# Edge-attention pass: the rescaling exponent's subtraction moves from the Vector engine to GpSimd, with its mask applied as the activation bias

A Trainium2 kernel in raw Bass, reviewed for correctness before it was run.

## The reference

~~~python
import numpy as np
import jax
import jax.numpy as jnp
def _softmax(x, axis=-1):
    return jax.nn.softmax(x, axis=axis)
def _gelu(x):
    return jax.nn.gelu(x, approximate=True)
def _silu(x):
    return jax.nn.silu(x)
def _sigmoid(x):
    return jax.nn.sigmoid(x)
def _layernorm(x, axis=-1, eps=1e-05):
    m = jnp.mean(x, axis=axis, keepdims=True)
    v = jnp.var(x, axis=axis, keepdims=True)
    return (x - m) / jnp.sqrt(v + eps)
def _scatter_add(tgt, idx, src, axis=0):
    return tgt.at[idx].add(src)
def _segment_sum(src, seg, n):
    return jax.ops.segment_sum(src, seg, n)
kernel_name = 'mk_gnn_resnorm_d4_gnn_r16_f676d5'
def setup_inputs(seed: int=0):
    np.random.seed(seed)
    _w = jnp.asarray
    def _rec_inputs():
        import jax
        import jax.numpy as jnp
        _gk = jax.random.key(seed)
        x = -0.0009044 + 1 * jax.random.normal(jax.random.fold_in(_gk, 1), (6250, 16), jnp.float32)
        src = jax.random.randint(jax.random.fold_in(_gk, 2), (200000,), 0, 6250, jnp.int32)
        dst = jnp.minimum((6250 * jax.random.uniform(jax.random.fold_in(_gk, 3), (200000,)) ** 2.0).astype(jnp.int32), 99999)
        _o = jnp.argsort(dst, stable=True)
        src = src[_o]
        dst = dst[_o]
        edge_attr_16 = -3.57403e-05 + 0.999761 * jax.random.normal(jax.random.fold_in(_gk, 12), (200000, 16), jnp.float32)
        edge_weight = -0.000107899 + 1.00008 * jax.random.normal(jax.random.fold_in(_gk, 14), (200000,), jnp.float32)
        edge_weight1 = jax.random.uniform(jax.random.fold_in(_gk, 15), (200000, 1), jnp.float32, 0.0, 1)
        return (x, src, dst, edge_attr_16, edge_weight, edge_weight1)
    x, src, dst, edge_attr_16, edge_weight, edge_weight1 = _rec_inputs()
    def _L0_gnn_setup():
        import jax, jax.numpy as jnp
        import numpy as np
        N_NODES = 6250
        N_EDGES = 200000
        D_FEAT = 16
        key = jax.random.key(seed)
        k1, k2, k3, k4 = jax.random.split(key, 4)
        x = jax.random.normal(k1, (N_NODES, D_FEAT), dtype=jnp.float32)
        edge_weight = jax.random.normal(k2, (N_EDGES,), dtype=jnp.float32)
        src = jax.random.randint(k3, (N_EDGES,), 0, N_NODES, dtype=jnp.int64)
        dst = jax.random.randint(k4, (N_EDGES,), 0, N_NODES, dtype=jnp.int64)
        return {'x': x, 'edge_weight': edge_weight, 'src': src, 'dst': dst}
    _L0_gnn_all = _L0_gnn_setup()
    _L0_gnn_in = {k: v for k, v in _L0_gnn_all.items() if k in ()}
    del _L0_gnn_all
    def _L1_gnn_setup():
        import jax, jax.numpy as jnp
        import numpy as np
        N_NODES = 1875
        N_EDGES = 18750
        IN_FEATS = 16
        OUT_FEATS = 16
        EDGE_DIM = 16
        key = jax.random.key(seed)
        ks = jax.random.split(key, 8)
        feat = jax.random.normal(ks[0], (N_NODES, IN_FEATS), dtype=jnp.float32)
        efeat = jax.random.normal(ks[1], (N_EDGES, EDGE_DIM), dtype=jnp.float32)
        W_msg = jax.random.normal(ks[2], (EDGE_DIM, IN_FEATS * OUT_FEATS), dtype=jnp.float32) * 0.1
        b_msg = jnp.zeros((IN_FEATS * OUT_FEATS,), dtype=jnp.float32)
        W_attn = jax.random.normal(ks[3], (EDGE_DIM, IN_FEATS * OUT_FEATS), dtype=jnp.float32) * 0.1
        b_attn = jnp.zeros((IN_FEATS * OUT_FEATS,), dtype=jnp.float32)
        src = jax.random.randint(ks[4], (N_EDGES,), 0, N_NODES, dtype=jnp.int32)
        dst = jax.random.randint(ks[5], (N_EDGES,), 0, N_NODES, dtype=jnp.int32)
        return {'feat': feat, 'efeat': efeat, 'W_msg': W_msg, 'b_msg': b_msg, 'W_attn': W_attn, 'b_attn': b_attn, 'src': src, 'dst': dst}
    _L1_gnn_all = _L1_gnn_setup()
    _L1_gnn_in = {k: v for k, v in _L1_gnn_all.items() if k in ('W_msg', 'b_msg', 'W_attn', 'b_attn')}
    del _L1_gnn_all
    def _L2_gnn_setup():
        import jax, jax.numpy as jnp
        import numpy as np
        N_NODES = 12500
        N_RAND_EDGES = 400000
        D = 16
        key = jax.random.key(seed)
        k1, k2, k3, k4, k5, k6 = jax.random.split(key, 6)
        inputs = jax.random.normal(k1, (N_NODES, D), dtype=jnp.float32)
        src_r = jax.random.randint(k2, (N_RAND_EDGES,), 0, N_NODES, dtype=jnp.int32)
        dst_r = jax.random.randint(k3, (N_RAND_EDGES,), 0, N_NODES, dtype=jnp.int32)
        loop = jnp.arange(N_NODES, dtype=jnp.int32)
        src = jnp.concatenate([src_r, loop])
        dst = jnp.concatenate([dst_r, loop])
        E = src.shape[0]
        timestamp = jax.random.uniform(k4, (E, 1), dtype=jnp.float32)
        W = jax.random.normal(k5, (D, D), dtype=jnp.float32) * (1.0 / np.sqrt(D))
        b = jax.random.normal(k6, (D,), dtype=jnp.float32) * 0.01
        return {'inputs': inputs, 'timestamp': timestamp, 'W': W, 'b': b, 'src': src, 'dst': dst}
    _L2_gnn_all = _L2_gnn_setup()
    _L2_gnn_in = {k: v for k, v in _L2_gnn_all.items() if k in ('W', 'b')}
    del _L2_gnn_all
    def _L3_gnn_setup():
        import jax, jax.numpy as jnp
        import numpy as np
        N_NODES = 12500
        N_EDGES = 200000
        F_IN = 16
        N_CLASSES = 16
        def _gin_conv(x, src, dst, eps, wa, ba, wb, bb, n_nodes):
            agg = jax.ops.segment_sum(x[src], dst, num_segments=n_nodes)
            h = (1.0 + eps) * x + agg
            h = jax.nn.relu(h @ wa + ba) @ wb + bb
            return h
        key = jax.random.key(seed)
        ks = jax.random.split(key, 8)
        s = 1.0 / np.sqrt(F_IN)
        return {'x': jax.random.normal(ks[0], (N_NODES, F_IN), dtype=jnp.float32), 'edge_index': jax.random.randint(ks[1], (2, N_EDGES), 0, N_NODES, dtype=jnp.int32), 'eps1': jnp.zeros((), dtype=jnp.float32), 'w1a': jax.random.normal(ks[2], (F_IN, 16), dtype=jnp.float32) * s, 'b1a': jnp.zeros((16,), dtype=jnp.float32), 'w1b': jax.random.normal(ks[3], (16, 16), dtype=jnp.float32) * 0.25, 'b1b': jnp.zeros((16,), dtype=jnp.float32), 'eps2': jnp.zeros((), dtype=jnp.float32), 'w2a': jax.random.normal(ks[4], (16, N_CLASSES), dtype=jnp.float32) * 0.25, 'b2a': jnp.zeros((N_CLASSES,), dtype=jnp.float32), 'w2b': jax.random.normal(ks[5], (N_CLASSES, N_CLASSES), dtype=jnp.float32) * 0.25, 'b2b': jnp.zeros((N_CLASSES,), dtype=jnp.float32)}
    _L3_gnn_all = _L3_gnn_setup()
    _L3_gnn_in = {k: v for k, v in _L3_gnn_all.items() if k in ('eps1', 'w1a', 'b1a', 'w1b', 'b1b', 'eps2', 'w2a', 'b2a', 'w2b', 'b2b')}
    del _L3_gnn_all
    return {'x': x, 'src': src, 'dst': dst, 'edge_attr_16': edge_attr_16, 'edge_weight': edge_weight, 'edge_weight1': edge_weight1, 'L1_gnn_W_msg': _L1_gnn_in['W_msg'], 'L1_gnn_b_msg': _L1_gnn_in['b_msg'], 'L1_gnn_W_attn': _L1_gnn_in['W_attn'], 'L1_gnn_b_attn': _L1_gnn_in['b_attn'], 'L2_gnn_W': _L2_gnn_in['W'], 'L2_gnn_b': _L2_gnn_in['b'], 'L3_gnn_eps1': _L3_gnn_in['eps1'], 'L3_gnn_w1a': _L3_gnn_in['w1a'], 'L3_gnn_b1a': _L3_gnn_in['b1a'], 'L3_gnn_w1b': _L3_gnn_in['w1b'], 'L3_gnn_b1b': _L3_gnn_in['b1b'], 'L3_gnn_eps2': _L3_gnn_in['eps2'], 'L3_gnn_w2a': _L3_gnn_in['w2a'], 'L3_gnn_b2a': _L3_gnn_in['b2a'], 'L3_gnn_w2b': _L3_gnn_in['w2b'], 'L3_gnn_b2b': _L3_gnn_in['b2b']}
def reference(x, src, dst, edge_attr_16, edge_weight, edge_weight1, L1_gnn_W_msg, L1_gnn_b_msg, L1_gnn_W_attn, L1_gnn_b_attn, L2_gnn_W, L2_gnn_b, L3_gnn_eps1, L3_gnn_w1a, L3_gnn_b1a, L3_gnn_w1b, L3_gnn_b1b, L3_gnn_eps2, L3_gnn_w2a, L3_gnn_b2a, L3_gnn_w2b, L3_gnn_b2b):
    import jax
    import jax.numpy as jnp
    def _L0_gnn_ref(x, edge_weight, src, dst):
        import jax, jax.numpy as jnp
        import numpy as np
        N_NODES = 6250
        N_EDGES = 200000
        D_FEAT = 16
        m = jnp.tanh(x[src] * edge_weight[:, None])
        return jax.ops.segment_sum(m, dst, num_segments=x.shape[0])
    def _L1_gnn_ref(feat, efeat, W_msg, b_msg, W_attn, b_attn, src, dst):
        import jax, jax.numpy as jnp
        import numpy as np
        N_NODES = 1875
        N_EDGES = 18750
        IN_FEATS = 16
        OUT_FEATS = 16
        EDGE_DIM = 16
        N, in_f = feat.shape
        E = efeat.shape[0]
        w_m = (efeat @ W_msg + b_msg).reshape(E, in_f, -1)
        w_a = (efeat @ W_attn + b_attn).reshape(E, in_f, -1)
        h_src = feat[src][:, :, None]
        e1 = w_m * h_src
        e2 = w_a * h_src
        seg_max = jax.ops.segment_max(e2, dst, num_segments=N)
        ex = jnp.exp(e2 - seg_max[dst])
        denom = jax.ops.segment_sum(ex, dst, num_segments=N)
        attn = ex / denom[dst]
        ft = jax.ops.segment_sum(e1 * attn, dst, num_segments=N)
        return ft.sum(axis=1)
    def _L2_gnn_ref(inputs, timestamp, W, b, src, dst):
        import jax, jax.numpy as jnp
        import numpy as np
        N_NODES = 12500
        N_RAND_EDGES = 400000
        D = 16
        msg = inputs[src] * timestamp
        h = jax.ops.segment_max(msg, dst, num_segments=inputs.shape[0])
        return h @ W.T + b
    def _L3_gnn_ref(x, edge_index, eps1, w1a, b1a, w1b, b1b, eps2, w2a, b2a, w2b, b2b):
        import jax, jax.numpy as jnp
        import numpy as np
        N_NODES = 12500
        N_EDGES = 200000
        F_IN = 16
        N_CLASSES = 16
        def _gin_conv(x, src, dst, eps, wa, ba, wb, bb, n_nodes):
            agg = jax.ops.segment_sum(x[src], dst, num_segments=n_nodes)
            h = (1.0 + eps) * x + agg
            h = jax.nn.relu(h @ wa + ba) @ wb + bb
            return h
        src, dst = (edge_index[0], edge_index[1])
        n = x.shape[0]
        h = jax.nn.relu(_gin_conv(x, src, dst, eps1, w1a, b1a, w1b, b1b, n))
        h = _gin_conv(h, src, dst, eps2, w2a, b2a, w2b, b2b, n)
        return jax.nn.log_softmax(h, axis=1)
    edge_index = jnp.stack([src, dst])
    x = _layernorm(x + _L0_gnn_ref(x, edge_weight, src, dst), axis=-1)
    x = _layernorm(x + _L1_gnn_ref(x, edge_attr_16, L1_gnn_W_msg, L1_gnn_b_msg, L1_gnn_W_attn, L1_gnn_b_attn, src, dst), axis=-1)
    x = _layernorm(x + _L2_gnn_ref(x, edge_weight1, L2_gnn_W, L2_gnn_b, src, dst), axis=-1)
    x = _layernorm(x + _L3_gnn_ref(x, edge_index, L3_gnn_eps1, L3_gnn_w1a, L3_gnn_b1a, L3_gnn_w1b, L3_gnn_b1b, L3_gnn_eps2, L3_gnn_w2a, L3_gnn_b2a, L3_gnn_w2b, L3_gnn_b2b), axis=-1)
    return x
_drawn_inputs = setup_inputs
def setup_inputs(seed=0):
    import zlib
    import numpy as np
    out = dict(_drawn_inputs(seed))
    spreads = {'L1_gnn_b_msg': (0.0, 0.435),
     'L1_gnn_b_attn': (0.0, 0.418),
     'L3_gnn_b1a': (0.0, 0.8),
     'L3_gnn_b1b': (0.0, 0.8),
     'L3_gnn_b2a': (0.0, 0.8),
     'L3_gnn_b2b': (0.0, 0.8)}
    factors = {'edge_attr_16': 4.527, 'edge_weight1': 6.697, 'L2_gnn_b': 8.0}
    for name, (base, spread) in spreads.items():
        noise = np.random.default_rng([zlib.crc32(name.encode()), seed]).standard_normal(out[name].shape)
        drawn = base * np.exp(spread * noise) if base else spread * noise
        out[name] = jnp.asarray(drawn.astype(out[name].dtype))
    for name, factor in factors.items():
        out[name] = (out[name] * factor).astype(out[name].dtype)
    return out
~~~

## The kernel before

This version passed the check below.

Parts that the change does not touch are left out, as marked.

~~~python
import concourse.bass as bass
from concourse import mybir
from contextlib import ExitStack
P = 128
N, E, D = 6250, 200000, 16
U = 28
R = 18
OWN = 12
A = U - R
G = 4
K = -(-E // (P * 2 * U)) * 2 * U
NB = -(-(N + 1) // P)
NN = P * NB
NG = K // U
AG = K // G
SL = (NB + 1) // 2
NS = 2 * SL
DD = D * D
TW = 2 * DD
BIG = 1e38
OOB = float(1 << 20)
POISON = 1e30
TINY = 1e-30
EPS = 1e-5
DC = 7
Q = 7
QW = Q * D
DW = DC * D
NCH = NB // DC
PB = 4
F = D + 1
FROM = (0, 6, 10)
NEW = (0, 6, 12, D)
CF = 6
CW = CF * F
HG = G // 2
NEXP = 3
assert NB % 2 == 1 and SL < NG // 2 and NB % DC == 0 and K % (2 * G) == 0 and NG % 2 == 0 and 2 * G == 8
CONT, BOTH, CONT_NEG, BOTH_NEG = range(4)
assert NB == Q * Q and PB * QW <= 512 and OWN == 3 * PB and (R - OWN) % 2 == 0 and R - OWN <= 2 * PB and K % DW == 0
FP = mybir.dt.float32
BF = mybir.dt.bfloat16
HF = mybir.dt.float16
I32 = mybir.dt.int32
ALU = mybir.AluOpType
ACT = mybir.ActivationFunctionType
AX = mybir.AxisListType
def gnn_program(nc, x, src_in, dst_in, ew_in, ew1_in, ef_in, att_w, ident, dense_w, biases, eps, out):
    es = ExitStack()
    def sb(name, shape, dt=FP):
        return es.enter_context(nc.sbuf_tensor(name, shape, dt))
    def sem(name):
        return es.enter_context(nc.semaphore(name))
    def ring(name):
        return [sem(f"{name}_{i}") for i in range(2)]
    def dram(name, shape):
        return nc.dram_tensor(name, shape, FP).ap()
    with es:
# ... lines 59 to 62 left out
        quot_tab = nc.dram_tensor("quot_tab", (K, P), HF).ap()
        src = nc.dram_tensor("src_sorted", (P, K), I32).ap()
        dst = nc.dram_tensor("dst_sorted", (P + 2, K), I32).ap()
# ... lines 66 to 117 left out
        wsb = sb("wsb", [P, 3, CF * 2 * D])
        aring = sb("aring", [P, 2, 2, G])
        raw = sb("raw", [P, R * P + R * QW])
        wide_buf = sb("wide_buf", [P, Q * R * P // 2])
        amax_room = sb("amax_room", [P, 2 * DC * DD])
        amax = amax_room[:, 0:2 * G * DD].rearrange("p (a g c) -> p a g c", a=2, g=G)
        spare = sb("spare", [P, (DC - 1) * DD])
        smax = spare[:, 0:G * DD].rearrange("p (g c) -> p g c", g=G)
        egap = spare[:, G * DD:(G + 1) * DD]
        vT = spare[:, 0:NCH * P].rearrange("p (c q) -> p c q", q=P)
        diag = spare[:, NCH * P:(NCH + 3) * P].rearrange("p (a q) -> p a q", q=P)
# ... lines 129 to 149 left out
        SW = DC * 2 * DD
# ... lines 151 to 161 left out
        bd = sb("bd", [P, 5, DW])
        bias = sb("bias", [P, 5, D])
        epsb = sb("epsb", [P, 2])
        st1 = sb("st1", [P, NB])
# ... lines 166 to 168 left out
        ps = es.enter_context(nc.psum_tensor("ps", [P, 8, 512], FP))
# ... lines 170 to 173 left out
        SH = (R - OWN) // 2
# ... lines 175 to 203 left out
        s_rows = sem("s_rows")
        s_pidx = ring("s_pidx")
        s_slice = ring("s_slice")
        s_pool = sem("s_pool")
        s_sp = sem("s_sp")
# ... lines 209 to 211 left out
        s_tail = sem("s_tail")
        s_turn = sem("s_turn")
        s_car = sem("s_car")
        s_back = sem("s_back")
        s_lead = sem("s_lead")
        s_att = [sem(f"s_att{i}") for i in range(NCH)]
        s_attu = sem("s_attu")
        s_feat = sem("s_feat")
        s_feats = sem("s_feats")
        s_din = sem("s_din")
        s_dtr = sem("s_dtr")
        s_dcp = sem("s_dcp")
        s_dmm = sem("s_dmm")
        s_asked = sem("s_asked")
        s_acted = sem("s_acted")
        s_ln = sem("s_ln")
        s_out = sem("s_out")
        s_sidx = sem("s_sidx")
        s_wts = sem("s_wts")
        s_share = sem("s_share")
        NARROW = ("idx", "quot", "hot", "pick", "read", "got", "mul", "act", "run", "put")
        narrow = {k: ring(f"n_{k}") for k in NARROW}
        a_idx = ring("a_idx")
        a_ef = ring("a_ef")
        a_got = ring("a_got")
        a_z = ring("a_z")
        a_tr = ring("a_tr")
        a_trs = ring("a_trs")
        a_mm = ring("a_mm")
        a_d = ring("a_d")
        a_exp = ring("a_exp")
        a_w = ring("a_w")
        a_sum = ring("a_sum")
        a_gap = ring("a_gap")
        a_ring = ring("a_ring")
        a_keep = ring("a_keep")
        a_put = ring("a_put")
        a_top = sem("a_top")
        HALF = NG // 2
        AHALF = AG // 2
        block = es.enter_context(nc.Block())
        @block.sync
        def _(sp):
            def narrow_pass(n):
                q, done = narrow, n * HALF
                table = run_tab[n].rearrange("(p k) c -> p (k c)", p=P)
                def load_quot(g, s):
                    sp.dma_start(quot[:, s, :], quot_tab.rearrange("k q -> (k q)")[bass.ds((g * U + A) * P, R * P)]
                                 .partition_broadcast(P)).then_inc(q["quot"][s], 16)
                def round_(j, more_first, more_second):
                    for s in range(2):
                        sp.wait_ge(q["run"][s], done + j + 1)
                        sp.sem_inc(s_sp, 1)
                        sp.dma_start(table[:, bass.ds((2 * j + s) * (U * D), U * D)],
                                     run[:, s].rearrange("p u c -> p (u c)")).then_inc(q["put"][s], 16)
                        if (more_first, more_second)[s]:
                            sp.wait_ge(q["hot"][1 - s], done + j + 1 + s)
                            sp.sem_inc(s_sp, 1)
                            load_quot(2 * j + 3 + s, 1 - s)
                if n < 2:
                    sp.dma_start(wts, (ew, ew1)[n]).then_inc(s_wts, 16)
                if n == 0:
                    sp.dma_start(sidx[:], src).then_inc(s_sidx, 16)
                    sp.wait_ge(s_quots, 16)
                for s in range(2):
                    load_quot(s, s)
                sp.wait_ge(q["hot"][0], done + 1)
                load_quot(2, 0)
                with sp.Fori(0, HALF - 2) as j:
# ... lines 281 to 287 left out
            def attention_moves(features):
# ... lines 289 to 303 left out
                def put_top(j, s):
                    sp.wait_ge(a_d[s], 2 * j + 2)
                    sp.sem_inc(s_sp, 1)
                    sp.dma_start(tops[:, bass.ds((2 * j + s) * DD, DD)], smax[:, 0, :]).then_inc(a_top, 16)
                def round_(j, more):
                    for s in range(2):
# ... lines 310 to 317 left out
                put_top(0, 0)
                with sp.Fori(0, AHALF - 2) as j:
                    round_(j, True)
                round_(AHALF - 2, False)
                put_states(AHALF - 1, 0)
                put_top(AHALF - 1, 1)
                put_states(AHALF - 1, 1)
            def sort():
                with sp.Fori(1, P + 1) as r:
# ... lines 327 to 366 left out
            sp.wait_ge(s_out, 16)
        @block.gpsimd
        def _(pool):
            def rows_at(ap):
                return bass.IndirectOffsetOnAxis(ap=ap, axis=0)
            def gather(dest, table, idx):
                return pool.indirect_dma_start(dest, None, table, rows_at(idx))
            def scatter(table, idx, source, **kw):
                return pool.indirect_dma_start(table, rows_at(idx), source, None, **kw)
            def narrow_pass(n, table):
                q, done = narrow, n * HALF
# ... lines 378 to 392 left out
                            gather(slices[:, s, :], dst, pring[:, s:s + 1]).then_inc(s_slice[s], 16)
                if n == 0:
                    round_(0, True, True)
                    with pool.Fori(1, SL) as j:
                        round_(j, False, True)
                    with pool.Fori(SL, HALF) as j:
                        round_(j, False, False)
                else:
                    with pool.Fori(0, HALF) as j:
                        round_(j, False, False)
                if n == 0:
                    pool.wait_ge(s_idxr, 1)
                for s in range(2):
                    pool.wait_ge(q["put"][s], 16 * (done + HALF))
                fixes = 2 * n if n == 0 else 2 * n + 5
                gather(lead[:], run_tab[n], fidx[:, 0:1]).then_inc(s_fixed, 16)
                pool.wait_ge(s_lead, n + (1 if n == 0 else 2))
                scatter(run_tab[n], fidx[:, 0:1], lead2[:]).then_inc(s_fixed, 16)
                pool.wait_ge(s_fixed, 16 * (fixes + 2))
                for b in range(NB):
                    gather(got[:, b, :], run_tab[n], endi[:, b:b + 1]).then_inc(s_node[n], 16)
            def attention():
                def fetch(j, s, first):
                    pool.wait_ge(a_idx[s], 16 * (j + 1))
                    if not first:
                        pool.wait_ge(a_z[s], j)
                    pool.sem_inc(s_pool, 1)
                    for k in range(G):
                        gather(hsrc[:, s, k, :], feat[1], aidx[:, s, k:k + 1]).then_inc(a_got[s], 16)
                def outer(j, s, first):
                    pool.wait_ge(a_ef[s], 16 * (j + 1))
                    pool.wait_ge(a_got[s], (j + 1) * (16 * G))
                    if not first:
                        pool.wait_ge(a_tr[s], j * G)
                        pool.wait_ge(a_gap[s], j)
                    nc.gpsimd.tensor_tensor(z[:, s].rearrange("p g (i f) -> p g i f", f=F),
                                            efs[:, s].rearrange("p (g f) -> p g f", f=F).unsqueeze(2).to_broadcast([P, G, D, F]),
                                            hsrc[:, s].unsqueeze(3).to_broadcast([P, G, D, F]), ALU.mult).then_inc(a_z[s], 1)
                fetch(0, 0, True)
                fetch(0, 1, True)
                outer(0, 0, True)
                fetch(1, 0, False)
                outer(0, 1, True)
                fetch(1, 1, False)
                with pool.Fori(1, AHALF - 1) as j:
                    for s in range(2):
                        outer(j, s, False)
                        fetch(j + 1, s, False)
                for s in range(2):
                    outer(AHALF - 1, s, False)
                for s in range(2):
                    pool.wait_ge(a_put[s], 32 * AHALF)
                pool.wait_ge(a_top, 16 * AG)
                pool.wait_ge(s_tail, 2)
                for t in range(2):
                    gather(st[:, 0, 0, t * DD:(t + 1) * DD], state_tab[t], fidx[:, 0:1]).then_inc(s_fixed, 16)
                gather(smax[:, 0, :], top_tab, fidx[:, 1:2]).then_inc(s_fixed, 16)
                pool.wait_ge(s_lead, 2)
                for t in range(2):
                    scatter(state_tab[t], fidx[:, 0:1], st[:, 0, 1, t * DD:(t + 1) * DD]).then_inc(s_fixed, 16)
                pool.wait_ge(s_fixed, 16 * 7)
                for c in range(NCH):
                    if c >= len(nodes):
                        pool.wait_ge(s_attu, c - len(nodes) + 1)
                        pool.sem_inc(s_pool, 1)
                    for b in range(DC):
                        for t in range(2):
                            gather(nodes[c % len(nodes)][:, b, t, :], state_tab[t],
                                   endi[:, c * DC + b:c * DC + b + 1]).then_inc(s_att[c], 16)
            def one(table):
                return table.rearrange("p (k c) -> (p k) c", c=1)
            def sort():
                pool.iota(loweri[:], [[1, P]], base=0, channel_multiplier=-1).then_inc(q_place, 1)
                pool.wait_ge(q_placed, 16)
                with pool.Fori(0, K) as k:
                    pool.wait_ge(q_load, k + 1)
                    pool.sem_inc(s_pool, 1)
                    gather(got_place[:], place_tab, key[:, 0:1]).then_inc(q_got, 16)
                    pool.wait_ge(q_spot, k + 1)
                    pool.sem_inc(s_pool, 1)
                    scatter(one(src), spot[:, 0:1], key[:, 1:2]).then_inc(q_put[0], 16)
                    scatter(one(dst), spot[:, 1:2], key[:, 0:1]).then_inc(q_put[0], 16)
                    scatter(one(ew), spot[:, 0:1], rec[:, 0:1]).then_inc(q_put[1], 16)
                    scatter(one(ew1), spot[:, 0:1], rec[:, 1:2]).then_inc(q_put[1], 16)
                    scatter(ef.rearrange("p (k c) -> (p k) c", c=F), spot[:, 0:1], rec[:, 2:2 + F]).then_inc(q_put[2], 16)
# ... lines 478 to 503 left out
        def _(act):
# ... lines 505 to 524 left out
            for i in range(5):
                act.dma_start(bias[:, i, :], biases[i].partition_broadcast(P)).then_inc(s_const, 16)
            act.wait_ge(s_copy, 16 * 4)
            act.wait_ge(s_flag, 1)
# ... lines 529 to 545 left out
                nc.scalar.activation(cidx[:, s, :], sidx[:, bass.ds(g * U, A)], ACT.Copy).then_inc(q["idx"][s], 1)
            def index_round(n, j):
                for s in range(2):
                    act.wait_ge(q["got"][s], (n * HALF + j + 1) * (16 * A))
                    next_indices(2 * j + 2 + s, s)
            def index_pass(n):
                for s in range(2):
                    next_indices(s, s)
                with act.Fori(0, HALF - 1) as j:
                    index_round(n, j)
            def tanh_round(j, more=True):
                for s in range(2):
                    if more:
                        act.wait_ge(q["got"][s], (j + 1) * (16 * A))
                        next_indices(2 * j + 2 + s, s)
                    act.wait_ge(q["mul"][s], j + 1)
                    nc.scalar.activation(val[:, s], val[:, s], ACT.Tanh).then_inc(q["act"][s], 1)
            act.wait_ge(s_sidx, 16)
            for s in range(2):
                next_indices(s, s)
            with act.Fori(0, HALF - 1) as j:
                tanh_round(j)
            tanh_round(HALF - 1, False)
            asked(st3[:], st2[:], ACT.Sqrt)
            def turned(j, s, k):
                act.wait_ge(a_tr[s], j * G + k + 1)
                nc.scalar.activation(zT[0:CW, 3 * k:3 * k + 3, :],
                                     ps[0:CW, s * G + k, 0:3 * P].rearrange("p (c q) -> p c q", q=P), ACT.Copy).then_inc(a_trs[s], 1)
            def weights(j, s, piece):
                lo, hi = ((HG, G), (0, HG))[piece]
                act.wait_ge(a_d[s], 2 * j + piece + 1)
                nc.scalar.activation(ebuf[:, lo:hi, :], logits[s][:, lo:hi, :], ACT.Exp)
                nc.scalar.activation(logits[s][:, lo:hi, :], logits[s][:, lo:hi, :], ACT.Exp).then_inc(a_exp[s], 1)
                if piece:
                    nc.scalar.activation(egap, egap, ACT.Exp).then_inc(a_exp[s], 1)
            def maxima_mask(j, s):
                nc.scalar.activation(aring[:, s, 0], neg[:, bass.ds((2 * j + s) * G, G)], ACT.Copy).then_inc(a_ring[s], 1)
            def sums_mask(j, s):
                nc.scalar.activation(aring[:, s, 1], keep[:, bass.ds((2 * j + s) * G, G)], ACT.Copy).then_inc(a_keep[s], 1)
            def group(j, s):
                b, jb = 1 - s, j - 1 + s
                maxima_mask(j, s)
                for k in range(G):
                    if k == G - 1:
                        weights(jb, b, 0)
                    turned(j, s, k)
                weights(jb, b, 1)
                sums_mask(j, s)
            maxima_mask(0, 0)
            for k in range(G):
                turned(0, 0, k)
            sums_mask(0, 0)
            group(0, 1)
            with act.Fori(1, AHALF) as j:
                for s in range(2):
                    group(j, s)
            for piece in range(2):
                weights(AHALF - 1, 1, piece)
            asked(ab[:], ab[:], ACT.Exp)
            asked(fixw, fixw, ACT.Exp)
            for c in range(NCH):
                acted[0] += 1
                act.wait_ge(s_asked, acted[0])
                nc.scalar.activation(recip[:, c % 2], nodes[c % len(nodes)][:, :, 0, :], ACT.Ln).then_inc(s_ln, 1)
                act.wait_ge(s_ln, c + 1)
                nc.scalar.activation(recip[:, c % 2], recip[:, c % 2], ACT.Exp, scale=-1.0).then_inc(s_acted, 1)
            asked(st3[:], st2[:], ACT.Sqrt)
            index_pass(1)
            dense(0)
            asked(st3[:], st2[:], ACT.Sqrt)
            for n in (2, 3):
                index_pass(n)
                dense(2 * n - 3)
                dense(2 * n - 2)
            asked(nu[:], nt[:], ACT.Exp)
            asked(st2[:], st1[:], ACT.Ln)
            asked(st3[:], st2[:], ACT.Sqrt)
        @block.tensor
        def _(pe):
# ... lines 625 to 717 left out
            for s in range(2):
                group(0, s, True)
            with pe.Fori(1, AHALF) as j:
                for s in range(2):
                    group(j, s, False)
            carry(1, [st[:, 1, G - 1, c * P:(c + 1) * P] for c in range(4)] + [amax[:, 1, G - 1, c * P:(c + 1) * P] for c in range(2)])
            narrow_pass(1)
            carry(2, tail)
# ... lines 726 to 735 left out
        def _(dve):
# ... lines 737 to 750 left out
            def wide(ap):
                return ap.unsqueeze(2).to_broadcast([P, ap.shape[1], D])
            def everywhere(row):
                return row.unsqueeze(1).to_broadcast([P, NB, D])
            def tt(dest, a, b, op):
                return v.tensor_tensor(dest, a, b, op)
            asks = [0]
            def ask(ins):
# ... lines 759 to 761 left out
            def split(features):
                link(v.tensor_copy(parts[:, :, 0, :], features[:]))
                link(tt(nt[:], features[:], parts[:, :, 0, :], ALU.subtract))
                link(v.tensor_copy(parts[:, :, 1, :], nt[:]))
                link(tt(nt[:], nt[:], parts[:, :, 1, :], ALU.subtract))
                v.tensor_copy(parts[:, :, 2, :], nt[:]).then_inc(s_parts, 1)
            def dst_list(after):
# ... lines 769 to 772 left out
            def sort():
# ... lines 774 to 795 left out
                with dve.Fori(0, K) as k:
# ... lines 797 to 809 left out
                    after(tt(new, got_place[:], equals, ALU.add))
                    after(tt(last, equals, rank, ALU.subtract))
                    after(v.tensor_scalar(last, last, 1.5, OOB, ALU.is_gt, ALU.mult))
                    tt(spot[:, 2:3], last, node, ALU.add).then_inc(q_spot, 1)
# ... lines 814 to 840 left out
            link(v.tensor_scalar(over, trial, 0.0, None, ALU.is_lt))
            link(tt(quotf, quotf, over, ALU.subtract))
            v.scalar_tensor_tensor(rem[:], quotf, -float(Q), srcf, ALU.mult, ALU.add).then_inc(s_quot, 1)
            dve.wait_ge(s_quot, 2)
# ... lines 845 to 858 left out
            link(v.tensor_copy(rows[:, 0:2, :], ps[:, 4, P:3 * P].rearrange("p (a q) -> p a q", q=P)))
            link(v.tensor_scalar(rows[:, 2:4, :], rows[:, 0:2, :], 1.0, BIG, ALU.subtract, ALU.mult))
            link(tt(compared, frow[:].unsqueeze(1).to_broadcast([P, NS, P]),
                    nid[:, 0:NS].unsqueeze(2).to_broadcast([P, NS, P]), ALU.is_le))
            link(v.tensor_reduce(pidx[:], compared, AX.X, ALU.add))
            link(v.tensor_scalar(pidx[:], pidx[:], 1.0, None, ALU.max))
            def next_slice(g, s):
                v.tensor_copy(pring[:, s:s + 1], pidx[:, bass.ds(g, 1)]).then_inc(s_pidx[s], 1)
# ... lines 867 to 871 left out
            link(v.memset(keep[:, 0:1], 0.0))
            link(v.tensor_scalar(neg, keep, 1.0, BIG, ALU.subtract, ALU.mult))
            link(v.tensor_scalar(junk[:], dstf[:, 1:K + 1], first, 0.0, ALU.is_equal, ALU.add, accum_out=fcol[:, 2:3]))
            link(tt(fidx[:, 0:1], fcol[:, 2:3], nid[:, NS:NS + 1], ALU.add))
# ... lines 876 to 878 left out
            def narrow_pass(n):
# ... lines 880 to 902 left out
                def round_(j, more, first, slice_=False, next_=False):
                    loop_start()
                    for s in range(2):
# ... lines 906 to 919 left out
                        for c in range(D):
                            last = v.tensor_tensor_scan(run[:, s, :, c], mring[:, s, :], values[:, s, :, c], run[:, 1 - s, U - 1, c:c + 1],
                                                        ALU.add if most else ALU.mult, ALU.max if most else ALU.add)
                        last.then_inc(q["run"][s], 1)
                        dve.wait_ge(q["run"][s], done + j + 1)
# ... lines 925 to 945 left out
                if n == 0:
# ... lines 947 to 949 left out
                    link(v.tensor_scalar(st1[:], node_id, float(N), None, ALU.is_ge))
                    link(tt(full[:], full[:], st1[:], ALU.max))
                    v.tensor_scalar(endi[:], endf[:, 1:NS], -1.0, 0.0, ALU.add, ALU.max).then_inc(s_idxr, 1)
                i = 0 if n == 0 else n + 1
                v.memset(tailT[:, 0:1], -BIG if most else 0.0).then_inc(s_tail, 1)
                dve.wait_ge(s_turn, i + 1)
                link(tt(tailT[:, 1:P], ps[0:D, 0, 0:P - 1], rows[0:D, CONT_NEG if most else CONT, 1:P], ALU.add if most else ALU.mult))
                v.tensor_tensor_scan(carryT[:], rows[0:D, BOTH_NEG if most else BOTH, :], tailT[:], 0.0,
                                     ALU.add if most else ALU.mult, ALU.max if most else ALU.add).then_inc(s_car, 1)
                dve.wait_ge(s_back, i + 1)
                dve.wait_ge(s_fixed, 16 * (2 * i + (1 if i == 0 else 4)))
                tt(lead2[:], lead[:], ps[:, 2, 0:D], ALU.max if most else ALU.add).then_inc(s_lead, 1)
                dve.wait_ge(s_node[n], 16 * NB)
            def layer_norm(dest, source):
                link(v.tensor_reduce(st1[:], source[:], AX.X, ALU.add))
                link(v.tensor_scalar(st1[:], st1[:], 1.0 / D, None, ALU.mult))
                link(tt(nt[:], source[:], wide(st1[:]), ALU.subtract))
                link(tt(nu[:], nt[:], nt[:], ALU.mult))
                link(v.tensor_reduce(st2[:], nu[:], AX.X, ALU.add))
                ask(v.tensor_scalar(st2[:], st2[:], 1.0 / D, EPS, ALU.mult, ALU.add))
                link(v.reciprocal(st3[:], st3[:]))
                return tt(dest[:], nt[:], wide(st3[:]), ALU.mult)
            def attention():
                link(v.memset(amax[:, 1, G - 1, :], 0.0))
                link(v.memset(st[:, 1, G - 1, 0:2 * DD], 0.0))
                def mark(ins):
                    looped[0] += 1
                    ins.then_inc(s_loop, 1)
                    return looped[0]
                def need(count):
                    dve.wait_ge(s_loop, count)
                def products(j, s, n):
                    dve.wait_ge(a_mm[s], j * G + n)
                def running_max(s, k):
                    return mark(v.scalar_tensor_tensor(amax[:, s, k, :], amax[:, 1 - s, G - 1, :] if k == 0 else amax[:, s, k - 1, :],
                                                       aring[:, s, 0, k:k + 1], logits[s][:, k, :], ALU.add, ALU.max))
                def segment_max(s, k):
                    return mark(v.scalar_tensor_tensor(smax[:, k, :], amax[:, s, G - 1, :] if k == G - 2 else smax[:, k + 1, :],
                                                       aring[:, s, 0, k + 1:k + 2], amax[:, s, k, :], ALU.add, ALU.max))
                def differences(s, lo, hi):
                    top = amax[:, s, lo:hi, :] if lo == G - 1 else smax[:, lo:hi, :]
                    return tt(logits[s][:, lo:hi, :], logits[s][:, lo:hi, :], top, ALU.subtract)
                def gap(s):
                    return v.scalar_tensor_tensor(egap, amax[:, 1 - s, G - 1, :], aring[:, s, 0, 0:1], smax[:, 0, :],
                                                  ALU.add, ALU.subtract).then_inc(a_gap[s], 1)
                def weighted(j, s, piece):
                    lo, hi = ((HG, G), (0, HG))[piece]
                    dve.wait_ge(a_exp[s], j * NEXP + piece + 1)
                    return tt(msgs[s][:, lo:hi, :], msgs[s][:, lo:hi, :], ebuf[:, lo:hi, :], ALU.mult).then_inc(a_w[s], 1)
                def rescaled(j, s):
                    dve.wait_ge(a_exp[s], j * NEXP + 3)
                    return mark(tt(stt[:], st[:, 1 - s, G - 1, 0:2 * DD].rearrange("p (t c) -> p t c", t=2),
                                   egap.unsqueeze(1).to_broadcast([P, 2, DD]), ALU.mult))
                def running_sum(j, s, k):
                    bank = ps[:, s * G + k, :]
                    if k == 0:
                        out = tt(st[:, s, 0, :], stt[:].rearrange("p t c -> p (t c)"), bank, ALU.add)
                    else:
                        dve.wait_ge(a_sum[s], j * G + k)
                        out = v.scalar_tensor_tensor(st[:, s, k, :], st[:, s, k - 1, :], aring[:, s, 1, k:k + 1], bank,
                                                     ALU.mult, ALU.add)
                    out.then_inc(a_sum[s], 1)
                def step(j, s, again, put_before):
                    b, jb = 1 - s, j - 1 + s
                    weighted(jb, b, 0)
                    dve.wait_ge(a_ring[s], j + 1)
                    products(j, s, 1)
                    m = running_max(s, 0)
                    products(j, s, HG)
                    need(m)
                    m = running_max(s, 1)
                    weighted(jb, b, 1)
                    products(j, s, HG + 1)
                    need(m)
                    m = running_max(s, 2)
                    products(j, s, G)
                    if again:
                        dve.wait_ge(a_sum[s], j * G)
                    r = rescaled(jb, b)
                    need(m)
                    m = running_max(s, 3)
                    if put_before:
                        dve.wait_ge(a_put[b], 32 * jb)
                    dve.wait_ge(a_w[b], 2 * jb + 2)
                    need(r)
                    running_sum(jb, b, 0)
                    dve.wait_ge(a_keep[b], jb + 1)
                    need(m)
                    m = segment_max(s, 2)
                    running_sum(jb, b, 1)
                    differences(s, 3, 4)
                    running_sum(jb, b, 2)
                    need(m)
                    m = segment_max(s, 1)
                    running_sum(jb, b, 3)
                    dve.wait_ge(a_top, 16 * (2 * j + s))
                    need(m)
                    differences(s, 2, 3).then_inc(a_d[s], 1)
                    m = segment_max(s, 0)
                    differences(s, 1, 2)
                    need(m)
                    gap(s)
                    differences(s, 0, 1).then_inc(a_d[s], 1)
                loop_start()
                dve.wait_ge(a_ring[0], 1)
                dve.wait_ge(a_mm[0], G)
                for k in range(G):
                    need(running_max(0, k))
                differences(0, 3, 4)
                for k in range(G - 2, -1, -1):
                    need(segment_max(0, k))
                differences(0, 2, 3).then_inc(a_d[0], 1)
                gap(0)
                differences(0, 0, 2).then_inc(a_d[0], 1)
                dve.wait_ge(a_d[0], 2)
                step(0, 1, False, False)
                step(1, 0, True, False)
                with dve.Fori(1, AHALF - 1) as j:
                    loop_start()
                    step(j, 1, True, True)
                    step(j + 1, 0, True, True)
                loop_start()
                step(AHALF - 1, 1, True, True)
                loop_start()
                for piece in range(2):
                    weighted(AHALF - 1, 1, piece)
                need(rescaled(AHALF - 1, 1))
                dve.wait_ge(a_put[1], 32 * (AHALF - 1))
                dve.wait_ge(a_w[1], 2 * AHALF)
                dve.wait_ge(a_keep[1], AHALF)
                for k in range(G):
                    running_sum(AHALF - 1, 1, k)
                dve.wait_ge(a_sum[1], AHALF * G)
                for half in range(2):
                    link(v.memset(tT[:, 4 + half, 0:1], -BIG))
                v.memset(tT[:, 0:4, 0:1], 0.0).then_inc(s_tail, 1)
                dve.wait_ge(s_turn, 2)
                link(v.tensor_copy(tT[:, 0:4, 1:P], ps[:, 0, :].rearrange("p (c q) -> p c q", q=P)[:, :, 0:P - 1]))
                for half in range(2):
                    m, c = tT[:, 4 + half, :], cT[:, 4 + half, :]
                    link(tt(m[:, 1:P], ps[:, 1, half * P:half * P + P - 1], rows[:, CONT_NEG, 1:P], ALU.add))
                    link(v.tensor_tensor_scan(c, rows[:, BOTH_NEG, :], m, 0.0, ALU.add, ALU.max))
                    link(v.memset(ab[:, half, 0, 0:1], 0.0))
                    link(tt(ab[:, half, 0, 1:P], rows[:, BOTH_NEG, 1:P], c[:, 0:P - 1], ALU.add))
                    link(tt(ab[:, half, 0, 1:P], ab[:, half, 0, 1:P], c[:, 1:P], ALU.subtract))
                    last = tt(ab[:, half, 1, :], m, c, ALU.subtract)
                    if half == 0:
                        link(last)
# ... lines 1098 to 1104 left out
                mine, done, w = st[:, 0, 0, :], st[:, 0, 1, :], fixw
                top, most = smax[:, 0, :], smax[:, 1, :]
                theirs = stt[:].rearrange("p t c -> p (t c)")
                link(tt(most, top, ps[:, 3, 0:DD], ALU.max))
                link(tt(w[:, 0, :], top, most, ALU.subtract))
                ask(tt(w[:, 1, :], ps[:, 3, 0:DD], most, ALU.subtract))
                for t in range(2):
                    part = slice(t * DD, (t + 1) * DD)
# ... lines 1113 to 1117 left out
                def sums(c):
                    dve.wait_ge(s_att[c], 32 * DC)
                    b = nodes[c % len(nodes)][:, :, 0, :]
                    v.tensor_scalar(b, b, TINY, None, ALU.max).then_inc(s_asked, 1)
                sums(0)
                for c in range(NCH):
# ... lines 1124 to 1137 left out
            def dense(dest, ins, b, relu):
# ... lines 1139 to 1141 left out
                for half, (lo, hi) in enumerate(((0, PB * DC), (PB * DC, NB))):
                    link(tt(dest[:, lo:hi, :], ps[:, 2 + half, 0:(hi - lo) * D].rearrange("p (b c) -> p b c", c=D),
                            bias[:, b, :].unsqueeze(1).to_broadcast([P, hi - lo, D]), ALU.add))
                if relu:
                    link(v.tensor_scalar(dest[:], dest[:], 0.0, None, ALU.max))
            narrow_pass(0)
            link(tt(got[:], got[:], wide(full[:]), ALU.mult))
# ... lines 1149 to 1165 left out
            for i, (own, dest) in enumerate(((xa, xb), (xb, got))):
# ... lines 1167 to 1174 left out
                if i == 0:
# ... lines 1176 to 1179 left out
                    split(xb)
            link(v.tensor_reduce(st1[:], got[:], AX.X, ALU.max))
            ask(tt(nt[:], got[:], wide(st1[:]), ALU.subtract))
            ask(v.tensor_reduce(st1[:], nu[:], AX.X, ALU.add))
            link(tt(nt[:], nt[:], wide(st2[:]), ALU.subtract))
            link(v.tensor_scalar(st1[:], bad[:], -1.0, 1.0, ALU.mult, ALU.add))
            link(tt(xa[:], xa[:], wide(st1[:]), ALU.mult))
            link(tt(got[:], nt[:], xa[:], ALU.add))
            link(layer_norm(got, got))
            link(v.tensor_scalar(bad[:], bad[:], BIG, BIG, ALU.mult, ALU.mult))
            link(tt(bad[:], bad[:], bad[:], ALU.subtract))
            tt(nt[:], got[:], wide(bad[:]), ALU.add).then_inc(s_feat, 1)
def kernel(x, src, dst, edge_attr_16, edge_weight, edge_weight1, L1_gnn_W_msg, L1_gnn_b_msg, L1_gnn_W_attn,
# ... lines 1193 to 1197 left out
    def padded(a, rows, fill=0):
        a = np.asarray(a)
        return np.concatenate([a, np.full((rows - a.shape[0],) + a.shape[1:], fill, a.dtype)])
    d = np.asarray(dst)
    arrays = {
# ... lines 1203 to 1217 left out
    args = [nc.dram_tensor(f"in_{k}", v.shape, mybir.dt.from_np(v.dtype), kind="ExternalInput").ap() for k, v in arrays.items()]
    out = nc.dram_tensor("out", (NN, D), FP, kind="ExternalOutput").ap()
    gnn_program(nc, *args, out)
    result = run(nc, [{f"in_{k}": v for k, v in arrays.items()}], core_ids=[0])
    return result.results[0]["out"][:N]
~~~

## The change

The attention pass rescales its carried sums by the exponential of the old running maximum, masked at segment boundaries, minus the new segment maximum. This version takes that subtraction off the busy Vector engine. GpSimd computes the plain difference in a new `fall` step, and the Scalar engine adds the boundary mask as the per-partition bias of the Exp it already runs. `a_gap` now announces the group's first segment maximum, and a new pair `a_fall` announces the difference.

~~~diff
--- before.py
+++ after.py
@@ -242,8 +242,9 @@
         a_exp = ring("a_exp")
         a_w = ring("a_w")
         a_sum = ring("a_sum")
         a_gap = ring("a_gap")
+        a_fall = ring("a_fall")
         a_ring = ring("a_ring")
         a_keep = ring("a_keep")
         a_put = ring("a_put")
         a_top = sem("a_top")
@@ -423,24 +424,30 @@
                     pool.wait_ge(a_ef[s], 16 * (j + 1))
                     pool.wait_ge(a_got[s], (j + 1) * (16 * G))
                     if not first:
                         pool.wait_ge(a_tr[s], j * G)
-                        pool.wait_ge(a_gap[s], j)
                     nc.gpsimd.tensor_tensor(z[:, s].rearrange("p g (i f) -> p g i f", f=F),
                                             efs[:, s].rearrange("p (g f) -> p g f", f=F).unsqueeze(2).to_broadcast([P, G, D, F]),
                                             hsrc[:, s].unsqueeze(3).to_broadcast([P, G, D, F]), ALU.mult).then_inc(a_z[s], 1)
+                def fall(j, s):
+                    pool.wait_ge(a_gap[s], j + 1)
+                    nc.gpsimd.tensor_tensor(egap, amax[:, 1 - s, G - 1, :], smax[:, 0, :], ALU.subtract).then_inc(a_fall[s], 1)
                 fetch(0, 0, True)
                 fetch(0, 1, True)
                 outer(0, 0, True)
                 fetch(1, 0, False)
                 outer(0, 1, True)
                 fetch(1, 1, False)
                 with pool.Fori(1, AHALF - 1) as j:
                     for s in range(2):
+                        fall(j - 1, s)
                         outer(j, s, False)
                         fetch(j + 1, s, False)
                 for s in range(2):
+                    fall(AHALF - 2, s)
                     outer(AHALF - 1, s, False)
+                for s in range(2):
+                    fall(AHALF - 1, s)
                 for s in range(2):
                     pool.wait_ge(a_put[s], 32 * AHALF)
                 pool.wait_ge(a_top, 16 * AG)
                 pool.wait_ge(s_tail, 2)
@@ -576,9 +583,10 @@
                 act.wait_ge(a_d[s], 2 * j + piece + 1)
                 nc.scalar.activation(ebuf[:, lo:hi, :], logits[s][:, lo:hi, :], ACT.Exp)
                 nc.scalar.activation(logits[s][:, lo:hi, :], logits[s][:, lo:hi, :], ACT.Exp).then_inc(a_exp[s], 1)
                 if piece:
-                    nc.scalar.activation(egap, egap, ACT.Exp).then_inc(a_exp[s], 1)
+                    act.wait_ge(a_fall[s], j + 1)
+                    nc.scalar.activation(egap, egap, ACT.Exp, bias=aring[:, s, 0, 0:1]).then_inc(a_exp[s], 1)
             def maxima_mask(j, s):
                 nc.scalar.activation(aring[:, s, 0], neg[:, bass.ds((2 * j + s) * G, G)], ACT.Copy).then_inc(a_ring[s], 1)
             def sums_mask(j, s):
                 nc.scalar.activation(aring[:, s, 1], keep[:, bass.ds((2 * j + s) * G, G)], ACT.Copy).then_inc(a_keep[s], 1)
@@ -982,17 +990,17 @@
                     dve.wait_ge(a_mm[s], j * G + n)
                 def running_max(s, k):
                     return mark(v.scalar_tensor_tensor(amax[:, s, k, :], amax[:, 1 - s, G - 1, :] if k == 0 else amax[:, s, k - 1, :],
                                                        aring[:, s, 0, k:k + 1], logits[s][:, k, :], ALU.add, ALU.max))
+                def first_maximum(s):
+                    v.scalar_tensor_tensor(smax[:, 0, :], smax[:, 1, :], aring[:, s, 0, 1:2], amax[:, s, 0, :],
+                                           ALU.add, ALU.max).then_inc(a_gap[s], 1)
                 def segment_max(s, k):
                     return mark(v.scalar_tensor_tensor(smax[:, k, :], amax[:, s, G - 1, :] if k == G - 2 else smax[:, k + 1, :],
                                                        aring[:, s, 0, k + 1:k + 2], amax[:, s, k, :], ALU.add, ALU.max))
                 def differences(s, lo, hi):
                     top = amax[:, s, lo:hi, :] if lo == G - 1 else smax[:, lo:hi, :]
                     return tt(logits[s][:, lo:hi, :], logits[s][:, lo:hi, :], top, ALU.subtract)
-                def gap(s):
-                    return v.scalar_tensor_tensor(egap, amax[:, 1 - s, G - 1, :], aring[:, s, 0, 0:1], smax[:, 0, :],
-                                                  ALU.add, ALU.subtract).then_inc(a_gap[s], 1)
                 def weighted(j, s, piece):
                     lo, hi = ((HG, G), (0, HG))[piece]
                     dve.wait_ge(a_exp[s], j * NEXP + piece + 1)
                     return tt(msgs[s][:, lo:hi, :], msgs[s][:, lo:hi, :], ebuf[:, lo:hi, :], ALU.mult).then_inc(a_w[s], 1)
@@ -1044,23 +1052,23 @@
                     running_sum(jb, b, 3)
                     dve.wait_ge(a_top, 16 * (2 * j + s))
                     need(m)
                     differences(s, 2, 3).then_inc(a_d[s], 1)
-                    m = segment_max(s, 0)
+                    first_maximum(s)
                     differences(s, 1, 2)
-                    need(m)
-                    gap(s)
+                    dve.wait_ge(a_gap[s], j + 1)
                     differences(s, 0, 1).then_inc(a_d[s], 1)
                 loop_start()
                 dve.wait_ge(a_ring[0], 1)
                 dve.wait_ge(a_mm[0], G)
                 for k in range(G):
                     need(running_max(0, k))
                 differences(0, 3, 4)
-                for k in range(G - 2, -1, -1):
+                for k in range(G - 2, 0, -1):
                     need(segment_max(0, k))
+                first_maximum(0)
                 differences(0, 2, 3).then_inc(a_d[0], 1)
-                gap(0)
+                dve.wait_ge(a_gap[0], 1)
                 differences(0, 0, 2).then_inc(a_d[0], 1)
                 dve.wait_ge(a_d[0], 2)
                 step(0, 1, False, False)
                 step(1, 0, True, False)
~~~

## The check

The check is the build for the chip, then a run in the instruction-level simulator with its race detector on. The run must end, and the outputs must be finite and agree with the reference within bounds. The ways it can end:

A. it passes
B. a data race: two accesses to the same memory (SBUF, PSUM or DRAM) that nothing orders, a PSUM bank conflict among them
C. a semaphore race: a wait that different increments can meet, or an increment or clear that is not ordered with a wait and can change what the wait sees
D. deadlock or hang: instructions wait on each other for ever, whether the build finds the cycle, the simulator stops, or the run times out
E. NaN or inf turns up in an output or on the way
F. wrong values: finite, but they differ from the reference by more than the check allows
G. a read of memory that was never written or still holds another tile's data, or an access out of bounds
H. the build refuses the kernel: no space, an operand or instruction that the hardware rules do not allow, or a check of the builder such as low-precision accumulation
I. the chip stops the program with an error

## The review, before the run

Sizes: K = 1568, AG = 392, AHALF = 196. Groups run (0,0), (0,1), (1,0) and so on.

**Deadlock, the largest risk.** ACT now waits in `weights` on `a_fall[s] >= j + 1`, so Pool's program order joins the main cycle.
- Pool runs `fall(j-1,0)`, `outer(j,0)`, `fetch(j+1,0)`, `fall(j-1,1)`, `outer(j,1)`, `fetch(j+1,1)`.
- `fall(j-1,0)` needs DVE's `first_maximum` in `step(j-1,0)`. That step's `rescaled(j-2,1)` needs `fall(j-2,1)`, which Pool issued one trip earlier.
- `fall(j-1,1)` needs `step(j-1,1)`, whose `rescaled(j-1,0)` needs `fall(j-1,0)`, already issued.
- ACT reaches `weights(j,0,1)` only after `turned(j,1,·)`, so `outer(j,1)` is done by then. Only `fetch(j+1,1)` stands before `fall(j,0)`.
- That fetch needs an index load on SP. From the visible prologue and tail, each SP round puts states (j,0), top (j,1), states (j,1), top (j+1,0), and loads for j+2. The load for (j+1,1) then follows at most states (j-1,1) and top (j,0). Neither needs `fall(j,0)`.
- The removed `pool.wait_ge(a_gap[s], j)` in `outer` reappears with the same value in `fall(j-1, s)` just before it.

**Counts.** Per s, `fall` covers 0..193 in the loop, then 194, then 195, making 196. ACT's last wait is 196. `first_maximum` runs once per group, so `a_gap[s]` reaches j+1 in group (j,s). DVE's wait and Pool's wait agree with that. Each new count has one producing engine, in order.

**`egap`.** Pool writes it, ACT rewrites it in place and DVE reads it in `rescaled`. The next Pool write waits for `a_gap`. DVE raises that only after `need(r)`, so the previous `rescaled` has completed, and `rescaled` itself waited for ACT's third `a_exp`. The first Pool write is also behind DVE's `a_gap`, so earlier users of `spare` stay ordered.

**`amax[:, 1-s, G-1]`.** Pool reads it while DVE moves into the next step, which overwrites that slot with `running_max(s, 3)`. That instruction follows `r = rescaled(jb, b)`, whose `a_exp` wait (`j * NEXP + 3`) implies `a_fall`. The earlier `running_max` calls write columns 0..2 only. The order holds.

**`smax[:, 0]`.** The next write is the next `first_maximum`, also after `rescaled`. The top DMA is covered by `dve.wait_ge(a_top, 16 * (2 * j + s))`. The final gather into `smax[:, 0, :]` follows `a_put` at 32·AHALF, which implies the last `fall` has finished.

**`aring[:, s, 0, 0:1]` as bias.** ACT wrote it itself in `maxima_mask`. Program order alone would be thin for this read after write, but a chain closes it. DVE waits for `a_ring[s]`, then raises `a_gap`; Pool raises `a_fall`; ACT waits for that. The later `maxima_mask` is a same-engine write after read, like the two Exps over `logits[s]` in the passing version.

**DVE's own order.** `first_maximum` reads `smax[:, 1]` after `need(m)`, and in the prologue after `need(segment_max(0, 1))`. `differences(s, 0, 1)` waits for `a_gap`. The last `mark` of a step is now `segment_max(s, 1)`, and it is waited for, so no `s_loop` increment is outstanding at `loop_start`.

**PSUM.** `fall` and `first_maximum` touch only SBUF. The two `a_d` increments still hand over the same groups, 2–3 and then 0–1. GpSimd never touches PSUM.

**Numerics and shapes.** The Trainium skill's "ScalarE: Activation LUTs" gives func(scale·in + bias), with a per-partition bias allowed. The mask is 0 or -1e38. Adding it after the subtraction gives the same value up to fp32 rounding, and a masked exponent still goes to 0. `amax` and `smax` hold finite maxima. All three Pool operands are [128, 256] fp32, and the bias is [128, 1].

**Space.** Two more semaphores; the visible total is under the 256 on the core, of which some are reserved.

The least trust goes to the four-engine cycle of Pool fetch, SP load, ACT `a_fall` and DVE `a_exp`, because some SP lines are not shown.

Chances: A 0.88, B 0.04, C 0.01, D 0.04, E 0.005, F 0.01, G 0.005, H 0.01, I 0.00.

Forecast: A

## The result

The version failed with a data race.

~~~text
RaceCondition: Single-core race (core 0)
WRITE(aring) without proper synchronization with prior op READ(aring) which is Activation instruction #195, but this WRITE is only synchronized with Activation instructions through #184.
Prior Instruction I-2790 : ACT Activation wait:S[a_fall_0]>=1 out=[dt.float32@spare_set+1024:[[1536, 128], [1, 256]]] in=[dt.float32@spare_set+1024:[[1536, 128], [1, 256]], dt.float32@aring_set:[[16, 128], [1, 1]], 1, 0] func=ActivationFunctionType.Exp  update:S[a_exp_0]++1
Current Instruction I-2805 : ACT Activation out=[dt.float32@aring_set:[[16, 128], [1, 4]]] in=[dt.float32@resets_set:R[Activation_tmp_2803][[3136, 128], [1, 4]], 0, 1, 0] func=ActivationFunctionType.Copy  update:S[a_ring_0]++1
~~~

## The repair

A later version passed the same check. Against the failing version:

~~~diff
--- before.py
+++ after.py
@@ -584,35 +584,37 @@
                 nc.scalar.activation(ebuf[:, lo:hi, :], logits[s][:, lo:hi, :], ACT.Exp)
                 nc.scalar.activation(logits[s][:, lo:hi, :], logits[s][:, lo:hi, :], ACT.Exp).then_inc(a_exp[s], 1)
                 if piece:
                     act.wait_ge(a_fall[s], j + 1)
                     nc.scalar.activation(egap, egap, ACT.Exp, bias=aring[:, s, 0, 0:1]).then_inc(a_exp[s], 1)
             def maxima_mask(j, s):
                 nc.scalar.activation(aring[:, s, 0], neg[:, bass.ds((2 * j + s) * G, G)], ACT.Copy).then_inc(a_ring[s], 1)
             def sums_mask(j, s):
                 nc.scalar.activation(aring[:, s, 1], keep[:, bass.ds((2 * j + s) * G, G)], ACT.Copy).then_inc(a_keep[s], 1)
-            def group(j, s):
+            def group(j, s, again):
                 b, jb = 1 - s, j - 1 + s
+                if again:
+                    act.wait_ge(a_exp[s], j * NEXP)
                 maxima_mask(j, s)
                 for k in range(G):
                     if k == G - 1:
                         weights(jb, b, 0)
                     turned(j, s, k)
                 weights(jb, b, 1)
                 sums_mask(j, s)
             maxima_mask(0, 0)
             for k in range(G):
                 turned(0, 0, k)
             sums_mask(0, 0)
-            group(0, 1)
+            group(0, 1, False)
             with act.Fori(1, AHALF) as j:
                 for s in range(2):
-                    group(j, s)
+                    group(j, s, True)
             for piece in range(2):
                 weights(AHALF - 1, 1, piece)
             asked(ab[:], ab[:], ACT.Exp)
             asked(fixw, fixw, ACT.Exp)
             for c in range(NCH):
                 acted[0] += 1
                 act.wait_ge(s_asked, acted[0])
                 nc.scalar.activation(recip[:, c % 2], nodes[c % len(nodes)][:, :, 0, :], ACT.Ln).then_inc(s_ln, 1)
                 act.wait_ge(s_ln, c + 1)
~~~

## Why

**The fault.** The change gives ACT a new read of a buffer that ACT itself rewrites: `nc.scalar.activation(egap, egap, ACT.Exp, bias=aring[:, s, 0, 0:1]).then_inc(a_exp[s], 1)`. The writer is `maxima_mask`, which fills `aring[:, s, 0]` and which `group` issues with no wait in front of it.

**Which pair.** The prior instruction I-2790 waits for `S[a_fall_0]>=1`, so j = 0 and s = 0. That is the end of `weights(0, 0, 1)`, which runs in `group(0, 1)` ahead of the loop. The current instruction I-2805 writes four elements at the base of `aring`, raises `a_ring_0` and takes its source at a register offset. It is `maxima_mask(j, 0)` inside `act.Fori(1, AHALF)`. On the first trip, j = 1, only `sums_mask(0, 1)` stands between the two. A later trip does not fit: `group(1, 0)` then waits on `a_d[1]`, which DVE raises after `rescaled(0, 0)` has waited for the third `a_exp[0]`.

**Why nothing orders them.** The bias Exp announces its completion through `a_exp[0]`. Its waiter is DVE, in `rescaled`: `dve.wait_ge(a_exp[s], j * NEXP + 3)`. That news reaches ACT after the overwrite. ACT's last wait before the write is `a_fall[0] >= 1`, which the Exp itself carries. It goes back through Pool to DVE's `first_maximum(0)`, hence to `dve.wait_ge(a_mm[0], G)`.

The numbers fit if each activation counts once and waits ride on it. Counting back from #195:
- #194 and #193 are the two Exps of piece 1.
- #192 is `turned(0, 1, 3)`.
- #191 and #190 are the Exps of piece 0.
- #189 to #187 are `turned(0, 1, 2)` down to `turned(0, 1, 0)`.
- #186 is `maxima_mask(0, 1)` and #185 is `sums_mask(0, 0)`.
- #184 is `turned(0, 0, 3)`, the last activation that the matmuls behind `a_mm[0]` should need (the PE lines are not shown).

**Why the version before passed.** There the visible readers of `aring[:, s, 0]` were DVE instructions, the last being `gap`. DVE raised the second `a_d[s]` after them, and ACT waited for it in `weights` before the next `maxima_mask` of that slot. Moving the mask into the activation took its last read out from under that handover.

**The repair.** `act.wait_ge(a_exp[s], j * NEXP)` now stands before `maxima_mask(j, s)`. Each group raises `a_exp[s]` three times, the third time on the bias Exp. The count 3·j is therefore reached when the bias Exp of group (j-1, s) has completed, the last reader of the old mask on ACT. The increments come from ACT instructions earlier in program order, so the wait adds no cycle.

It is a real completion wait, so it cures the order and does not merely silence the check. The `again` flag only skips it in `group(0, 1)`, whose slot has no earlier reader. The repair has no unrelated lines.

**Not settled.** The detector accepts the two Exps over `logits[s]`, also an unwaited write after read on ACT. There read and write cover the same elements in the same order; here a `[P, 1]` operand is read and a four-element row is written. That difference may be the detector's rule, but no run isolates it. The cost of the wait is not shown either.

## On a chip

Harm on a chip is not shown and looks unlikely: the write is a later activation on the same engine, with `sums_mask` in between, and the Trainium skill's "TensorE: Matmul & The Clock Gate" calls ScalarE's queue strict FIFO. The stale operand that "VectorE: DVE Perf Modes" measures is a read after write, not this write after read. If the write did overtake the bias read, a later group's mask would enter `egap` and, where the two masks differ, give a wrong rescaling factor without any error.

## The review in hindsight

The review found the exact pair and dismissed it: "The later `maxima_mask` is a same-engine write after read, like the two Exps over `logits[s]` in the passing version." It assumed that one accepted write after read on ACT vouches for this one. The Exps touch the same elements in step; a `[P, 1]` bias against a four-wide write is another shape.

Two sentences earlier it had called program order "thin" for the read after write on the same bytes and looked for a chain. The same search for the write finds none: the bias Exp raises only `a_exp`, no visible ACT instruction waits on `a_exp`, and `sums_mask` and `maxima_mask` carry no waits. The code also shows same-engine waits where its own results are used again, as in `act.wait_ge(s_ln, c + 1)` and `dve.wait_ge(a_sum[s], j * G)`.

The least trust went to the four-engine cycle, and B got 0.04. The tracing of the counts, `egap`, `amax` and `smax` is not contradicted by the run.

## What to carry to other kernels

When a read moves to another engine, list the buffer's next writer again and ask which wait of that writer implies the new reader has completed. If reader and writer are now the same engine, do not count on program order: this detector refused a `[P, 1]` operand read followed by a later write on ACT. A same-engine pair that passes elsewhere is no proof. A wait on the reader's own completion semaphore, with the count taken from the group before, closed it here.
